# A change to a kernel

A Trainium2 kernel in raw Bass. Each change is traced through the code before it is run; then its result is given, and at the end why.

## The inputs

From the reference program:

~~~python
kernel_name = 'mk_conv_seq_d1_conv_nhwc64_566d78'
_drawn_inputs = setup_inputs
def setup_inputs(seed: int = 0):
    np.random.seed(seed)
    _w = jnp.asarray
    def _rec_inputs():
        import jax
        import jax.numpy as jnp
        _gk = jax.random.key(seed)
        x = 7.22e-05 + 1 * jax.random.normal(jax.random.fold_in(_gk, 1), (8, 128, 128, 64), jnp.float32)
        return x
    x = _rec_inputs()
    def _L0_conv_setup():
        import jax, jax.numpy as jnp
        import numpy as np
        KR = 3
        def _neighborhood(x):
            B, H, W, C = x.shape
            xp = jnp.pad(x, ((0, 0), (1, 1), (1, 1), (0, 0)))
            views = [xp[:, 1 + i:1 + i + H, 1 + j:1 + j + W, :] for i in (-1, 0, 1) for j in (-1, 0, 1)]
            return jnp.stack(views, axis=3)
        def _conv(x, w, b):
            return jax.lax.conv_general_dilated(x, w, window_strides=(1, 1), padding='SAME', dimension_numbers=('NHWC', 'HWIO', 'NHWC')) + b
        key = jax.random.key(seed)
        ks = jax.random.split(key, 10)
        B, H, W, D = (8, 128, 128, 64)
        g = lambda k, shape, fan: jax.random.normal(k, shape, jnp.float32) * np.float32(1.0 / np.sqrt(fan))
        return {'x': jax.random.normal(ks[0], (B, H, W, D), jnp.float32), 'Q_P': g(ks[1], (D, D), D), 'K_P': g(ks[2], (D, D), D), 'V_P': g(ks[3], (D, D), D), 'ff1_kernel': g(ks[4], (3, 3, D, D), 9 * D), 'ff1_bias': jax.random.normal(ks[5], (D,), jnp.float32) * 0.01, 'ff2_kernel': g(ks[6], (3, 3, D, 2 * D), 9 * D), 'ff2_bias': jax.random.normal(ks[7], (2 * D,), jnp.float32) * 0.01, 'ff3_kernel': g(ks[8], (3, 3, 2 * D, D), 9 * 2 * D), 'ff3_bias': jax.random.normal(ks[9], (D,), jnp.float32) * 0.01}
    _L0_conv_all = _L0_conv_setup()
    _L0_conv_in = {k: v for k, v in _L0_conv_all.items() if k in ('Q_P', 'K_P', 'V_P', 'ff1_kernel', 'ff1_bias', 'ff2_kernel', 'ff2_bias', 'ff3_kernel', 'ff3_bias', )}
    del _L0_conv_all
    return {
        "x": x,
        "L0_conv_Q_P": _L0_conv_in["Q_P"],
        "L0_conv_K_P": _L0_conv_in["K_P"],
        "L0_conv_V_P": _L0_conv_in["V_P"],
        "L0_conv_ff1_kernel": _L0_conv_in["ff1_kernel"],
        "L0_conv_ff1_bias": _L0_conv_in["ff1_bias"],
        "L0_conv_ff2_kernel": _L0_conv_in["ff2_kernel"],
        "L0_conv_ff2_bias": _L0_conv_in["ff2_bias"],
        "L0_conv_ff3_kernel": _L0_conv_in["ff3_kernel"],
        "L0_conv_ff3_bias": _L0_conv_in["ff3_bias"],
    }
def setup_inputs(seed=0):
    import zlib
    import numpy as np
    out = dict(_drawn_inputs(seed))
    spreads = {}
    factors = {'L0_conv_ff1_bias': 21.716, 'L0_conv_ff2_bias': 8.0, 'L0_conv_ff3_bias': 8.0}
    for name, (base, spread) in spreads.items():
        noise = np.random.default_rng([zlib.crc32(name.encode()), seed]).standard_normal(out[name].shape)
        drawn = base * np.exp(spread * noise) if base else spread * noise
        out[name] = jnp.asarray(drawn.astype(out[name].dtype))
    for name, factor in factors.items():
        out[name] = (out[name] * factor).astype(out[name].dtype)
    return out
~~~

## The kernel

This version passes the check below. Parts that the changes do not touch are left out, as marked.

~~~python
from contextlib import ExitStack
import concourse.bass as bass
from concourse import mybir
import numpy as np
F32 = mybir.dt.float32
F32R = mybir.dt.float32r
BF16 = mybir.dt.bfloat16
ALU = mybir.AluOpType
ACT = mybir.ActivationFunctionType
AX_X = mybir.AxisListType.X
IMAGES, H, W, C = 8, 128, 128, 64
PAIRS = IMAGES // 2
BAND = 8
BANDS = H // BAND
STEPS = BANDS + 1
ALL_STEPS = PAIRS * STEPS
PATCH = 8
HALO = PATCH + 2
KEYS = HALO * HALO
PATCHES = W // PATCH
GROUP = 4
GROUPS = PATCHES // GROUP
HALF = PATCHES // 2
WP = W + 2
WT = W // 2
RP = BAND // 2
RUN = PAIRS * BANDS
LOADS = RUN + 1
FINAL = RUN + 1
FIRST = 0
DRAIN, LAST = BANDS, BANDS + 1
NEG = -3.0e38
FULL = slice(0, 128)
LOWER, UPPER = slice(0, C), slice(C, 128)
STREAMS = (2, 1, 0, 3)
PARTS = (slice(1, 3), slice(0, 4, 3))
CONV1, CONV3, ODD, EVEN = range(4)
FILLS = 12
ACT_READS, DVE_READS, RELUS = 5, 9, 3
def fill_of(which, j):
    return j if which == CONV3 else 4 + 2 * j + (which == EVEN)
def bank_of(which, j):
    return j if which == CONV3 else 2 * j + (which == EVEN)
V, MIX, ASK = 1, 2, 3
def pairs1(k):
    return (0, 1) if k == DRAIN else (0, RP)
def pairs2(k):
    return (0, 1) if k == DRAIN else (0, RP)
def pairs3(k):
    return (0, 2) if k == LAST else (0, RP)
def pairs(which, k):
    return (pairs1, pairs3, pairs2, pairs2)[which](k)
def new_slots(which, k):
    return {CONV1: 1, ODD: 1, EVEN: 2}[which] if k == DRAIN else RP
def build(nc, x_bands, x_keys, qt2, kt, vbd, w1, w2, w3, b1, b2, b3, window, eye, eye16, out):
    with ExitStack() as ctx:
        def sb(name, shape, dt):
            return ctx.enter_context(nc.sbuf_tensor(name, shape, dt))
        def pb(name, shape):
            return ctx.enter_context(nc.psum_tensor(name, shape, F32))
        def sem(name):
            return ctx.enter_context(nc.semaphore(name))
# ... lines 63 to 65 left out
        v_sb = sb("v_sb", [128, 128], F32)
# ... lines 67 to 69 left out
        w3f = sb("w3f", [128, 4, 4, 128], F32)
        bias = sb("bias", [128, 3], F32)
        window_sb = sb("window_sb", [128, KEYS], BF16)
        eye_sb = sb("eye_sb", [128, 128], F32)
        eye16_sb = sb("eye16_sb", [128, 128], BF16)
# ... lines 75 to 101 left out
        dodd = sb("dodd", [128, RP + 2, 4, 2, WT], F32)
        deven = sb("deven", [128, RP + 1, 4, 2, WT], F32)
        xc_of, xs_of = [xc], [xs]
        for t, lo in ((deven, 1), (dodd, 2)):
            flat = t[:, lo:lo + RP].rearrange("c s m i w -> c (s m i w)")
            xc_of.append(flat[:, 0:HALO * WP].rearrange("c (r w) -> c r w", w=WP))
            xs_of.append(flat[:, HALO * WP:HALO * WP + BAND * W // 2].rearrange("c (r w) -> c r w", w=W // 2))
        d_new = {CONV1: du, ODD: dodd[:, 2:RP + 2], EVEN: deven[:, 1:RP + 1]}
        at = 0
        raws = []
        for slots in (2, 2, 4, 4):
            n = slots * 3 * 128
            raws.append(work[:, at:at + n].rearrange("c (s t n) -> c s t n", s=slots, t=3))
            at += n
        half1 = work[:, at:at + 512].rearrange("c (i s n) -> c i s n", i=2, s=2)
        half2, half3 = (work[:, at + n:at + n + 512].rearrange("c (s n) -> c s n", s=4) for n in (512, 1024))
        w2_mid = dodd[:].rearrange("c s m i w -> c (s m i w)")[:, 0:1024].rearrange("c (m s n) -> c m s n", m=2, s=4)
        conv_banks = pb("conv_banks", [128, 4, 512])
        side_banks = pb("side_banks", [128, 4, 512])
        near_banks, far_banks = side_banks[:, 0:2], side_banks[:, 2:4]
        r_banks, first_banks = conv_banks[:, 2:4], conv_banks[:, 0:2]
        score_banks = (far_banks, near_banks)
        def conv2_bank(which, j):
            return conv_banks[:, bank_of(which, j)] if j < 2 else side_banks[:, 2 * (which == EVEN) + j % 2]
        const_in = sem("const_in")
        w1_in = sem("w1_in")
        w2_in = sem("w2_in")
        w3_in = sem("w3_in")
        w1_stage = [sem(f"w1{i}_stage") for i in range(2)]
        w2_stage = sem("w2_stage")
        w3_stage = sem("w3_stage")
        w1_ready = sem("w1_ready")
        w2_ready = sem("w2_ready")
        w3_ready = sem("w3_ready")
        zeroed = sem("zeroed")
        pool_zeroed = sem("pool_zeroed")
        qk_done = sem("qk_done")
        qk_ready = sem("qk_ready")
        xc_in = sem("xc_in")
        xk_in = sem("xk_in")
        xr_in = sem("xr_in")
        early_in = [sem(f"early{b}_in") for b in (1, 2)]
        first_xk_in = sem("first_xk_in")
        qk_in = sem("qk_in")
# ... lines 146 to 163 left out
        act_read = sem("act_read")
        dve_read = sem("dve_read")
# ... lines 166 to 171 left out
        out_ready = sem("out_ready")
# ... lines 173 to 178 left out
        def schedule(eng, step):
            def pair(p, last=False):
                g0 = p * BANDS
                step(g0 + 1, p, 1, g0 + 2, 0, ASK)
                with eng.Fori(0, (BANDS - 2) // 2 - (2 if last else 0)) as h:
                    for j in range(2):
                        step(g0 + h * 2 + (2 + j), p, 2 + j, g0 + h * 2 + (3 + j), 1 - j, ASK)
# ... lines 186 to 190 left out
            for n, att in enumerate((ASK, MIX, V, 0)):
                G = RUN - 4 + n
                step(G, PAIRS - 1, 2 + n % 2, G + 1, 1 - n % 2, att)
            step(RUN, PAIRS - 1, DRAIN, RUN, 0, 0)
        def filled(G, which, j):
            return G * FILLS + (fill_of(which, j) + 1)
        def act_reads(G, which, behind=0, image=1):
            n = {CONV1: 1 + image, CONV3: 3, ODD: 4, EVEN: 5}[which]
            return G * ACT_READS + (n + ACT_READS - ACT_READS * behind - (2 if G is FINAL else 0))
        def middle_read(G, which, behind=0, image=1):
            n = {CONV1: 1 + image, CONV3: 4, ODD: 6, EVEN: 7}[which]
            return G * DVE_READS + (n + DVE_READS - DVE_READS * behind - (3 if G is FINAL else 0))
        def outer_read(G, which, behind=0):
            n = {CONV1: 3, CONV3: 5, ODD: 8, EVEN: 9}[which]
            return G * DVE_READS + (n + DVE_READS - DVE_READS * behind - (3 if G is FINAL else 0))
        def half1_done(G, k, image):
            return G * 8 + (4 if k == DRAIN else 2 * image + 2)
        def relus(G, which, behind=0):
            return G * RELUS + ({CONV1: 1, ODD: 2, EVEN: 3}[which] - RELUS * behind)
        def parts(G, part, behind=0):
            return G * 2 + (part + 1 + 2 - 2 * behind)
        def carries(k, b):
            return b * 96 - {DRAIN: 0, LAST: 96}.get(k, 48)
        def streams_of(raw, mid):
            return (0, raw[:, :, 0]), (1, mid[:, 0]), (2, mid[:, 1]), (3, raw[:, :, 2])
# ... lines 216 to 224 left out
        def split_weights(engine, wait, raw, wh, wl, mid, stage):
            wait(stage, 3)
            for m, g in streams_of(raw, mid):
                last = engine.tensor_copy(wh[:, m], g)
            last.then_inc(stage, 1)
            wait(stage, 4)
            for m, g in streams_of(raw, mid):
                last = engine.tensor_tensor(wl[:, m], g, wh[:, m].bitcast(F32), ALU.subtract)
            return last
        def whole_weights(engine, wait, raw, wf, half, stage):
            g0, g1, g2 = (raw[:, :, t] for t in range(3))
            engine.tensor_tensor(half, g0, g2, ALU.add).then_inc(stage, 1)
            wait(stage, 1)
            engine.tensor_tensor(wf[:, 1], half, g1, ALU.add)
            engine.tensor_tensor(wf[:, 2], half, g1, ALU.subtract).then_inc(stage, 1)
            wait(stage, 2)
            engine.tensor_copy(wf[:, 0], g0)
            engine.tensor_scalar(wf[:, 3], g2, -1.0, None, ALU.mult)
            return engine.tensor_scalar(wf[:, 1:3], wf[:, 1:3], 0.5, None, ALU.mult)
        @block.sync
        def _(sp):
            def load_xc(b, xc=xc, xc_in=xc_in):
                sp.dma_start(xc[:], x_bands[b]).then_inc(xc_in, 16)
            def load_xs(b, xs=xs, xs_in=xs_in):
                for rows, image in ((LOWER, UPPER), (UPPER, LOWER)):
                    sp.dma_start(xs[rows], x_bands[b][image, 1:1 + BAND, 1 + W // 2:1 + W]).then_inc(xs_in, 16)
            def load_xk(b, xk=xk, xk_in=xk_in):
                sp.dma_start(xk[:], x_keys[b]).then_inc(xk_in, 16)
            def load_xr(b):
                for i in range(2):
                    for odd, rows in ((i, LOWER), (1 - i, UPPER)):
                        sp.dma_start(xr[rows, :, i],
                                     x_bands[b][i * C:i * C + C, 1 + odd:1 + BAND:2, 1:1 + W]).then_inc(xr_in, 16)
            def keep(to, at, par, lo):
                for i, rows, image in ((0, FULL, FULL), (1, LOWER, UPPER), (1, UPPER, LOWER)):
                    sp.dma_start(kept[rows, to, at:at + 2, i],
                                 tf[image, par, lo:lo + 2, i, 1:1 + W]).then_inc(carried, 16)
            def keep_first(to, par):
                keep(to, 2, par, 0)
            def keep_last(to, par):
                keep(to, 0, par, 2)
            load_xc(0)
            load_xs(0)
            sp.dma_start(raws[0], w1).then_inc(w1_in, 16)
            for rows, other in ((LOWER, UPPER), (UPPER, LOWER)):
                sp.dma_start(raws[1][rows], w1[other]).then_inc(w1_in, 16)
            load_xk(0, first_xk, first_xk_in)
            sp.wait_ge(pool_zeroed, 1)
            load_xs(1, xs_of[1], early_in[0])
            load_xc(1, xc_of[1], early_in[0])
            load_xr(0)
            load_xs(2, xs_of[2], early_in[1])
            load_xc(2, xc_of[2], early_in[1])
            load_xk(1)
            sp.dma_start(raws[2], w2).then_inc(w2_in, 16)
            sp.dma_start(raws[3], w3).then_inc(w3_in, 16)
            sp.wait_ge(scores_done, 8)
            load_xs(3)
            load_xc(3)
            sp.wait_ge(t_ready, 1)
            load_xr(1)
            keep_first(1, 0)
            sp.wait_ge(mixed, 4)
            load_xk(2)
            slots = out.rearrange("c g s i w -> c (g s) i w")
            def store(G, p, k):
                lo, hi = pairs3(k)
                sp.wait_ge(out_ready, G + 1)
                first = (G + p) * RP
                if k == 1:
                    to = slots[:, bass.ds(first - RP, 12)].rearrange("c (n s) i w -> c n s i w", s=6)[:, :, 0:2]
                    sp.dma_start(to, sums[CONV3].rearrange("c (n s) i w -> c n s i w", n=2)).then_inc(sent, 16)
                else:
                    sp.dma_start(slots[:, bass.ds(first, hi - lo)], sums[CONV3][:, lo:hi]).then_inc(sent, 16)
            def step(G, p, k, b, par, att):
# ... lines 300 to 311 left out
                sp.wait_ge(tile_done, filled(G, CONV3, 3))
                sp.dma_start(dodd[:, 0:2], dodd[:, RP:RP + 2]).then_inc(v_kept, 16)
                sp.dma_start(deven[:, 0:1], deven[:, RP:RP + 1]).then_inc(v_kept, 16)
                if p is not None:
                    store(G, p, k)
                else:
                    sp.wait_ge(out_ready, G + 1)
                if k != DRAIN:
                    keep_last(k % 2, k % 2)
# ... lines 321 to 337 left out
        def _(pe):
            def await_r(b):
                pe.wait_ge(xc_in, b * 16 - 16)
                pe.wait_ge(xs_in, b * 32 - 32)
            def r_product(b, xc=xc, xs=xs):
                near, far = xc[:, 1:1 + BAND, 1:65], xs[:]
                for n, band, done, swap in ((0, near, r_done[0], False), (1, far, r_done[1], True)):
                    for rows in (LOWER, UPPER):
                        to = (UPPER if rows is LOWER else LOWER) if swap else rows
                        bank = r_banks[to, n].rearrange("c (a r s) -> c a r s", r=PATCH, s=PATCH)
                        nc.tensor.matmul(bank, qk[rows],
                                         band[rows].rearrange("c r (a s) -> c a r s", s=PATCH),
                                         start=True, stop=True).then_inc(done, 1)
            banks = [[both[:, n, 0:GROUP * KEYS].rearrange("q (a n) -> q a n", n=KEYS) for n in range(2)]
                     for both in score_banks]
            def masks(half):
                mask = window_sb[:].rearrange("q (o n) -> q o n", o=1).broadcast_to([128, GROUP, KEYS])
                for n, swap in ((0, False), (1, True)):
                    for rows in (LOWER, UPPER):
                        to = (UPPER if rows is LOWER else LOWER) if swap else rows
                        nc.tensor.matmul(banks[half][n][to], eye16_sb[rows, rows], mask[rows], start=True, stop=False)
            def scores(b, half, xc=xc):
                for a in range(GROUP):
                    for n, swap in ((0, False), (1, True)):
                        patch = half * HALF + n * GROUP + a
                        for rows in (LOWER, UPPER):
                            to = (UPPER if rows is LOWER else LOWER) if swap else rows
                            mm = nc.tensor.matmul(banks[half][n][to, a], rq[rows, patch],
                                                  xc[rows, :, patch * PATCH:patch * PATCH + HALO],
                                                  start=False, stop=a == GROUP - 1)
                            if a == GROUP - 1:
                                mm.then_inc(scores_done, 1)
            def turn(b, half):
                for a in range(HALF):
                    for n, rows in enumerate((LOWER, UPPER)):
                        last = nc.tensor.transpose(score_banks[half][0:KEYS, n, a * C:(a + 1) * C],
                                                   prob[rows, 2 * half + a // GROUP, a % GROUP], eye_sb[rows, rows])
                        if a == HALF - 1:
                            last.then_inc(turned, 1)
            def mix(b, half, banks=far_banks, xk=xk):
                if half == 0 and b is not FIRST:
                    pe.wait_ge(xk_in, b * 16)
                pe.wait_ge(probt_ready, b * 2 + (half + 1))
                for a in range(HALF):
                    patch = half * HALF + a
                    for i, image in enumerate((LOWER, UPPER)):
                        last = nc.tensor.matmul(banks[image, half, a * C:(a + 1) * C], xk[:, patch, image],
                                                probt[:, half, i if a < GROUP else 1 - i, a], start=True, stop=True)
                last.then_inc(mixed, 1)
# ... lines 387 to 404 left out
            def wholes(k, outer, first, ahead=None):
                for i in range(2):
                    for n, m in enumerate((0, 3) if outer else (2, 1)):
                        if ahead and n == i == 1:
                            ahead()
                        for o in ((0,) if k == DRAIN else (0, 1)):
                            tap1(k, i, m, n, FULL, o, o, first and n == 0, n == 1 and (k == DRAIN or not first))
            def quarters(k, outer, first):
                for n, m in enumerate((0, 3) if outer else (2, 1)):
                    for i, rows, o in ((0, LOWER, 0), (0, UPPER, 1), (1, UPPER, 0), (1, LOWER, 1)):
                        if o == 1 or k != DRAIN:
                            tap1(k, i, m, n, rows, o, 1 - o, n == 0 and (first or k == DRAIN), n == 1 and not first)
            def conv3_tile(G, k, j, ahead=None):
                if j == 0:
                    pe.wait_ge(dve_read, middle_read(RUN, EVEN) if G is FINAL else middle_read(G, CONV1, image=0))
                elif j == 1 and G is not FINAL:
                    pe.wait_ge(dve_read, middle_read(G, CONV1))
                elif j == 2 and G is not FINAL:
                    pe.wait_ge(dve_read, outer_read(G, CONV1))
                lo, hi = pairs3(k)
                m, part = STREAMS[j], j // 2
# ... lines 426 to 458 left out
            def begin2(G, k, j, b, att):
                if j == 0:
                    pe.wait_ge(act_read, act_reads(G, CONV3))
                    pe.wait_ge(dve_read, middle_read(G, CONV3))
                    pe.wait_ge(du_high, G * 2 + 1)
                elif j == 1:
                    pe.wait_ge(dve_read, outer_read(G, CONV3))
                elif j == 2:
                    if att == ASK:
# ... lines 468 to 486 left out
            def end2(G, k, j, ahead=None):
                pe.wait_ge(half_done, G * 8 + (2 * j + 2))
                for n, (w, d) in enumerate(((w2h, duh), (w2l, duh), (w2h, dul))):
                    if ahead and n == 2:
                        ahead()
                    odd = tap2(k, ODD, j, LOWER, 1, w, d, False, n == 2)
                    even = tap2(k, EVEN, j, UPPER, 0, w, d, False, n == 2)
                odd.then_inc(tile_done, 1)
                even.then_inc(tile_done, 1)
            pe.wait_ge(qk_in, 32)
            nc.tensor.matmul(near_banks[:, 0, 0:C], qt_sb[:], kt_sb[:], start=True, stop=True).then_inc(qk_done, 1)
            pe.wait_ge(qk_ready, 1)
            pe.wait_ge(xc_in, 16)
            pe.wait_ge(xs_in, 32)
            def masked_scores(b):
                for half in range(2):
                    masks(half)
                    scores(b, half, xc_of[b])
            def turns(b):
                for half in range(2):
                    pe.wait_ge(prob_ready, b * 2 + (half + 1))
                    turn(b, half)
            r_product(0)
            pe.wait_ge(const_in, 16 * 7)
            pe.wait_ge(r_ready, 2)
            masked_scores(0)
            pe.wait_ge(early_in[0], 48)
            r_product(1, xc_of[1], xs_of[1])
            turns(0)
            pe.wait_ge(first_xk_in, 16)
            mix(FIRST, 0, first_banks, first_xk)
            mix(FIRST, 1, first_banks, first_xk)
            pe.wait_ge(probt_ready, 2)
            pe.wait_ge(r_ready, 4)
            masked_scores(1)
            pe.wait_ge(y_ready, 2)
            v_product(0, first_banks)
            pe.wait_ge(early_in[1], 48)
            r_product(2, xc_of[2], xs_of[2])
            turns(1)
            pe.wait_ge(probt_ready, 4)
            pe.wait_ge(r_ready, 6)
            masked_scores(2)
            pe.wait_ge(t_ready, 1)
            mix(1, 0, first_banks)
            mix(1, 1, first_banks)
            pe.wait_ge(w1_ready, 1)
            pe.wait_ge(dt_done, 2)
            pe.wait_ge(y_ready, 4)
            await_r(3)
            def await_next(G, b, att):
                if G is not RUN:
                    pe.wait_ge(dve_read, middle_read(G, EVEN))
                    if att:
                        pe.wait_ge(dt_done, b * 2 + 2)
                    else:
                        pe.wait_ge(t_kept, G * 16 + 32)
                    if att == ASK:
                        await_r(b + 3)
            def await_v(G, b, att):
                if att:
                    pe.wait_ge(dve_read, outer_read(G, EVEN, 1))
                    pe.wait_ge(y_ready, b * 2 + 2)
                if att == ASK:
                    pe.wait_ge(r_ready, b * 2 + 6)
            def await_turn(b, half):
                if half == 0:
                    pe.wait_ge(y_ready, b * 2 + 4)
                pe.wait_ge(prob_ready, b * 2 + (half + 5))
            def values_and_scores(b, att):
                if att:
                    v_product(b)
                if att == ASK:
                    masks(0)
                    scores(b + 2, 0)
                    pe.wait_ge(t_ready, b + 1)
                    pe.sem_inc(phase_begun)
                    masks(1)
                    scores(b + 2, 1)
            def first_step(b):
                G, k = FIRST, 0
                r_product(b + 2)
                wholes(k, False, True)
                quarters(k, False, False)
                pe.wait_ge(r_ready, b * 2 + 6)
                wholes(k, True, True)
                quarters(k, True, False)
                pe.wait_ge(w2_ready, 1)
                for _ in range(4):
                    pe.sem_inc(tile_done)
                turns(2)
                pe.wait_ge(probt_ready, 6)
                values_and_scores(b, ASK)
                for j in range(2):
                    begin2(G, k, j, b, ASK)
                    go_on2(G, k, j)
                for j in range(2):
                    end2(G, k, j)
                pe.wait_ge(exp_done, b * GROUPS + (2 * GROUPS + 2))
                mix(b + 1, 0)
                mix(b + 1, 1)
                pe.wait_ge(y_ready, b * 2 + 4)
                turns(b + 2)
                for j in (2, 3):
                    begin2(G, k, j, b, ASK)
                    go_on2(G, k, j)
                pe.wait_ge(w3_ready, 1)
                end2(G, k, 2)
                end2(G, k, 3, lambda: await_next(G, b, ASK))
            def step(G, k, b, att):
# ... lines 597 to 604 left out
                else:
                    quarters(k, False, True)
                    if att:
                        pe.wait_ge(dve_read, outer_read(G, ODD, 1))
                        pe.wait_ge(y_ready, b * 2 + 2)
                        pe.sem_inc(phase_begun)
                        v_product(b)
                    if att == ASK:
                        pe.wait_ge(dve_read, outer_read(G, EVEN, 1))
                        pe.wait_ge(r_ready, b * 2 + 5)
                        pe.sem_inc(phase_begun)
# ... lines 616 to 652 left out
            def pair(g0, last=False):
                step(g0 + 1, 1, g0 + 2, ASK)
                with pe.Fori(0, BANDS - 2 - (3 if last else 0)) as h:
                    step(g0 + h + 2, 2, g0 + h + 3, ASK)
# ... lines 657 to 667 left out
        def _(act):
            def exps(b, g):
                act.wait_ge(max_done, b * 2 + (g // 2 + 1))
                for a in range(GROUP):
                    last = nc.scalar.activation(prob[:, g, a], score_banks[g // 2][:, g % 2, a * KEYS:(a + 1) * KEYS],
                                                ACT.Exp, bias=negmax[:, g, a:a + 1],
                                                accum_out=expsum[:, g, a:a + 1])
                last.then_inc(exp_done, 1)
            def keep_y(b, half, banks=far_banks):
                act.wait_ge(mixed, b * 2 + (half + 1))
                nc.scalar.copy(y[:, half * HALF:half * HALF + HALF],
                               banks[:, half].rearrange("c (a n) -> c a n", n=C)).then_inc(y_ready, 1)
            def keep_r(b, half):
                act.wait_ge(r_done[half], b * 2 + 2)
                nc.scalar.copy(rq[:, half * HALF:half * HALF + HALF],
                               r_banks[:, half].rearrange("c (a n) -> c a n", n=C)).then_inc(r_ready, 1)
            def keep_turned(b, half):
                act.wait_ge(turned, b * 4 + (2 * half + 2))
                nc.scalar.copy(probt[:, half],
                               score_banks[half][0:KEYS].rearrange("n i (a q) -> n i a q", q=C)).then_inc(probt_ready, 1)
            def keep_u2(G, k, i):
                lo, hi = pairs1(k)
                act.wait_ge(conv1_done, half1_done(G, k, i))
                if i == 0:
                    act.wait_ge(dve_read, middle_read(G, ODD, 1))
                nc.scalar.copy(m2_sb[:, 0, lo:hi, i],
                               conv_banks[:, i, lo * 64:hi * 64].rearrange("c (s w) -> c s w",
                                                                           w=WT)).then_inc(act_read, 1)
            def keep_m2(G, k, which):
                lo, hi = pairs(which, k)
                act.wait_ge(tile_done, filled(G, which, 0))
                if which == CONV3:
                    act.wait_ge(dve_read, middle_read(RUN, EVEN) if G is FINAL else middle_read(G, EVEN, 1))
                else:
                    act.wait_ge(dve_read, middle_read(G, CONV1 if which == ODD else CONV3))
                bank = (conv_banks[:, 0] if which == CONV3 else conv2_bank(which, 0)).rearrange("c (s i w) -> c s i w",
                                                                                                i=2, w=WT)
                nc.scalar.copy(m2_sb[:, which % 2, lo:hi], bank[:, lo:hi]).then_inc(act_read, 1)
            def relu_conv1(G, k):
                act.wait_ge(dve_read, outer_read(G, CONV1))
                act.wait_ge(d_done[CONV1], parts(G, 1, 1))
                lo, hi = pairs1(k)
                to = relued[CONV1]
                rows = LOWER if k == DRAIN else FULL
                if k == DRAIN:
                    nc.scalar.copy(to[UPPER, 0, :, 1:1 + W], zeros[UPPER, 0])
                nc.scalar.activation(
                    to[rows, lo:hi, :, 1:1 + W].rearrange("c s i (w n) -> c n s i w", n=2),
                    sums1[rows, :, lo:hi], ACT.Relu, bias=bias[rows, 0:1]).then_inc(relu_done, 1)
            def relu_conv2(G, k, which, behind=0):
                act.wait_ge(dve_read, outer_read(G, which, behind))
                act.wait_ge(d_done[which], parts(G, 1, 1 + behind))
                lo, hi = pairs2(k)
                to = relued[which]
                if k == DRAIN and which == EVEN:
                    nc.scalar.copy(to[:, 1, :, 1:1 + W], zeros[:, 0])
                nc.scalar.activation(to[:, lo:hi, :, 1:1 + W], sums[which][:, lo:hi], ACT.Relu,
                                     bias=bias[:, 1:2]).then_inc(relu_done, 1)
            def u_high(G, k, part):
                act.wait_ge(d_done[CONV1], parts(G, part))
                if part == 0:
                    act.wait_ge(u_kept, G * 32 + 32)
                streams, n = PARTS[part], new_slots(CONV1, k)
                nc.scalar.copy(duh[:, 1:n + 1, streams], du[:, 0:n, streams]).then_inc(du_high, 1)
            for dst, src in ((qt_sb, qt2), (kt_sb, kt)):
                act.dma_start(dst[:], src).then_inc(qk_in, 16)
            for dst, src in ((window_sb, window), (eye16_sb, eye16), (eye_sb, eye), (v_sb, vbd)):
                act.dma_start(dst[:], src).then_inc(const_in, 16)
            for i, src in enumerate((b1, b2, b3)):
                act.dma_start(bias[:, i:i + 1], src).then_inc(const_in, 16)
            act.wait_ge(zeroed, 1)
            nc.scalar.copy(expinv[:, 0], expsum[:, 0])
            def halves(keep, b, *banks):
                for half in range(2):
                    keep(b, half, *banks)
            def attend(b):
                for g in range(GROUPS):
                    exps(b, g)
            halves(keep_r, 0)
            attend(0)
            halves(keep_r, 1)
            halves(keep_turned, 0)
            halves(keep_y, 0, first_banks)
            attend(1)
            halves(keep_r, 2)
            halves(keep_turned, 1)
            exps(2, 0)
            exps(2, 1)
            halves(keep_y, 1, first_banks)
            halves(keep_r, 3)
            exps(2, 2)
            exps(2, 3)
            act.wait_ge(pool_zeroed, 1)
            act.wait_ge(const_in, 16 * 7)
            def first_step(G, k, b):
                keep_u2(G, k, 0)
                keep_u2(G, k, 1)
                halves(keep_turned, b + 1)
                relu_conv1(G, k)
                keep_m2(G, k, CONV3)
                u_high(G, k, 0)
                attend(b + 2)
                halves(keep_y, b + 1)
                u_high(G, k, 1)
                halves(keep_turned, b + 2)
                keep_m2(G, k, ODD)
                keep_m2(G, k, EVEN)
            def step(G, p, k, b, par, att):
                if p is None:
                    return first_step(G, k, b)
                if att == ASK:
                    keep_r(b + 2, 0)
                    keep_r(b + 2, 1)
                relu_conv2(G, None, ODD, 1)
                relu_conv2(G, None, EVEN, 1)
                keep_u2(G, k, 0)
                keep_u2(G, k, 1)
                if att == ASK:
# ... lines 786 to 810 left out
        def _(dve):
            def max_scores(b, half):
                dve.wait_ge(scores_done, b * 8 + (4 * half + 4))
                nc.vector.tensor_reduce(negmax[:, 2 * half:2 * half + 2],
                                        score_banks[half][:, :, 0:GROUP * KEYS].rearrange("q g (a n) -> q g a n", n=KEYS),
                                        AX_X, ALU.max, negate=True).then_inc(max_done, 1)
            def scale(b, half):
                groups = slice(2 * half, 2 * half + 2)
                dve.wait_ge(exp_done, b * GROUPS + (2 * half + 2))
                nc.vector.reciprocal(expinv[:, groups], expsum[:, groups]).then_inc(inv_done, 1)
                dve.wait_ge(inv_done, b * 2 + (half + 1))
                p = prob[:, groups].rearrange("q g a n -> q (g a) n")
                inv = expinv[:, groups].rearrange("q g (a o) -> q (g a) o", o=1).broadcast_to([128, HALF, KEYS])
                nc.vector.tensor_tensor(p, p, inv, ALU.mult).then_inc(prob_ready, 1)
            def add_x(k, b, par, banks=near_banks):
                dve.wait_ge(v_done, b * 4 + 4)
                dve.wait_ge(xr_in, b * 64 + 64)
                if k is not None:
                    dve.wait_ge(carried, carries(k, b))
                for i in (1, 0):
                    o = tf[:, par, :, i, 1:1 + W].rearrange("c r (a s) -> c r a s", s=PATCH)
                    v = banks[:, i].rearrange("c (a r s) -> c r a s", r=RP, s=PATCH)
                    x = xr[:, :, i].rearrange("c r (a s) -> c r a s", s=PATCH)
                    last = nc.vector.tensor_tensor(o, v, x, ALU.add)
                last.then_inc(t_ready, 1)
            def finish(G, k, b):
                lo, hi = pairs3(k)
                dve.wait_ge(dve_read, outer_read(G, CONV3))
                dve.wait_ge(carried, carries(k, b))
                o = sums[CONV3][:, lo:hi]
                nc.vector.scalar_tensor_tensor(o, o, 0.0, kept[:, k % 2, lo:hi], ALU.max,
                                               ALU.add).then_inc(out_ready, 1)
            def transform(to, src, slots, part, done):
                if part == 0:
                    x1, x2 = (src[:, 0:slots, :, c:c + W - 1:2] for c in (1, 2))
                    nc.vector.tensor_tensor(to[:, 0:slots, 2], x2, x1, ALU.subtract)
                    nc.vector.tensor_tensor(to[:, 0:slots, 1], x1, x2, ALU.add).then_inc(done, 1)
                else:
                    x0, x2 = (src[:, 0:slots, :, c:c + W].rearrange("c s i (w m) -> c m s i w", m=2) for c in (0, 2))
                    outer = to[:, 0:slots, 0:4:3].rearrange("c s m i w -> c m s i w")
                    nc.vector.tensor_tensor(outer, x0, x2, ALU.subtract).then_inc(done, 1)
            def t_inputs(G, b, par, part):
                if part == 0:
                    dve.wait_ge(t_ready, b + 1)
                    if G is not None:
                        dve.wait_ge(t_kept, G * 16 + 32)
                    else:
                        dve.wait_ge(pool_zeroed, 1)
                transform(dt[:, 1:RP + 1], tf[:, par], RP, part, dt_done)
            def u_low(G, k, part):
                dve.wait_ge(du_high, G * 2 + (part + 1))
                streams, n = PARTS[part], new_slots(CONV1, k)
                nc.vector.tensor_tensor(dul[:, 1:n + 1, streams], du[:, 0:n, streams],
                                        duh[:, 1:n + 1, streams].bitcast(F32), ALU.subtract).then_inc(du_low, 1)
            def middle(G, k, which):
                lo, hi = pairs(which, k)
                bank = (conv_banks[:, 1] if which == CONV3 else conv2_bank(which, 1)).rearrange("c (s i w) -> c s i w",
                                                                                                i=2, w=WT)
                m1, m2 = bank[:, lo:hi], m2_sb[:, which % 2, lo:hi]
                left, right = (sums[which][:, lo:hi, :, n::2] for n in range(2))
                dve.wait_ge(act_read, act_reads(G, which))
                dve.wait_ge(tile_done, filled(G, which, 1))
                if which == CONV3:
                    dve.wait_ge(sent, G * 16 + 16)
                if which == CONV3:
                    nc.vector.scalar_tensor_tensor(left, m1, bias[:, 2:3], m2, ALU.add, ALU.add)
                    nc.vector.scalar_tensor_tensor(right, m1, bias[:, 2:3], m2, ALU.add,
                                                   ALU.subtract).then_inc(dve_read, 1)
                else:
                    nc.vector.tensor_tensor(left, m1, m2, ALU.add)
                    nc.vector.tensor_tensor(right, m1, m2, ALU.subtract).then_inc(dve_read, 1)
            def middle1(G, k, i):
                lo, hi = pairs1(k)
                m1 = conv_banks[:, i, 256 + lo * 64:256 + hi * 64].rearrange("c (s w) -> c s w", w=WT)
                m2 = m2_sb[:, 0, lo:hi, i]
                dve.wait_ge(act_read, act_reads(G, CONV1, image=i))
                dve.wait_ge(conv1_done, half1_done(G, k, i))
                nc.vector.tensor_tensor(sums1[:, 0, lo:hi, i], m1, m2, ALU.add)
                nc.vector.tensor_tensor(sums1[:, 1, lo:hi, i], m1, m2, ALU.subtract).then_inc(dve_read, 1)
            def outer1(G, k):
                dve.wait_ge(conv1_done, G * 8 + 8)
                dve.wait_ge(dve_read, middle_read(G, CONV1))
                if k != DRAIN:
                    m03 = conv_banks[:, 2:4].rearrange("c i (s w) -> c s i w", w=WT)
                    both = sums1.rearrange("c n s i w -> c (n s) i w")
                    nc.vector.tensor_tensor(both, m03, both, ALU.add).then_inc(dve_read, 1)
                else:
                    lo, hi = pairs1(k)
                    for n in range(2):
                        m = conv_banks[:, 2:4, n * 256 + lo * 64:n * 256 + hi * 64]
                        last = nc.vector.tensor_tensor(sums1[:, n, lo:hi], m.rearrange("c i (s w) -> c s i w", w=WT),
                                                       sums1[:, n, lo:hi], ALU.add)
                    last.then_inc(dve_read, 1)
            def outer3(G, k):
                lo, hi = pairs3(k)
                dve.wait_ge(tile_done, filled(G, CONV3, 3))
                dve.wait_ge(dve_read, middle_read(G, CONV3))
                for n in range(2):
                    m = conv_banks[:, bank_of(CONV3, 2 + n)].rearrange("c (s i w) -> c s i w", i=2, w=WT)[:, lo:hi]
                    o = sums[CONV3][:, lo:hi, :, n::2]
                    last = nc.vector.tensor_tensor(o, m, o, ALU.add)
                last.then_inc(dve_read, 1)
            def outer(G, k, which, behind=0):
                lo, hi = pairs(which, k)
                m03 = side_banks[:, 2 * (which == EVEN):2 * (which == EVEN) + 2, lo * 128:hi * 128]
                both = sums[which][:, lo:hi].rearrange("c s i (w n) -> c n (s i w)", n=2)
                dve.wait_ge(tile_done, filled(G, which, 3) if not behind else G * FILLS + (fill_of(which, 3) + 1 - FILLS))
                dve.wait_ge(dve_read, middle_read(G, which, behind))
                nc.vector.tensor_tensor(both, m03, both, ALU.add).then_inc(dve_read, 1)
            def inputs(G, k, which, part, behind=0):
                if part == 0:
                    dve.wait_ge(relu_done, relus(G, which, behind))
                    if which != CONV1:
                        dve.wait_ge(v_kept, G * 32 + (32 - 32 * behind))
                transform(d_new[which], relued[which], new_slots(which, k), part, d_done[which])
            for c in (0, WP - 1):
                for t in relued.values():
                    nc.vector.memset(t[:, :, :, c:c + 1], 0.0)
                for i in range(2):
                    nc.vector.memset(tf[:, i, :, :, c:c + 1], 0.0)
            nc.vector.memset(expsum[:], 0.0).then_inc(zeroed, 1)
            dve.wait_ge(qk_done, 1)
            nc.vector.tensor_copy(qk[:], near_banks[:, 0, 0:C]).then_inc(qk_ready, 1)
            def maxima(b):
                max_scores(b, 0)
                max_scores(b, 1)
            def scalings(b):
                scale(b, 0)
                scale(b, 1)
            maxima(0)
            dve.wait_ge(w1_in, 48)
            whole_weights(nc.vector, dve.wait_ge, raws[0], w1f[0], half1[:, 0], w1_stage[0])
            scalings(0)
            whole_weights(nc.vector, dve.wait_ge, raws[1], w1f[1], half1[:, 1], w1_stage[1]).then_inc(w1_ready, 1)
            maxima(1)
            dve.wait_ge(pool_zeroed, 1)
            add_x(None, 0, 0, first_banks)
            for part in range(2):
                t_inputs(None, 0, 0, part)
            scalings(1)
            dve.wait_ge(w2_in, 16)
            combine_weights(nc.vector, dve.wait_ge, raws[2], w2_mid, half2, w2_stage)
            maxima(2)
            split_weights(nc.vector, dve.wait_ge, raws[2], w2h, w2l, w2_mid, w2_stage).then_inc(w2_ready, 1)
            scalings(2)
            def first_step(G, k, b, par):
                middle1(G, k, 0)
                middle1(G, k, 1)
                outer1(G, k)
                dve.wait_ge(w3_ready, 1)
                inputs(G, k, CONV1, 0)
                add_x(k, b, par)
                maxima(b + 2)
                inputs(G, k, CONV1, 1)
                middle(G, k, CONV3)
                outer3(G, k)
                u_low(G, k, 0)
                finish(G, k, b)
                scalings(b + 2)
                t_inputs(G, b, par, 0)
                t_inputs(G, b, par, 1)
                u_low(G, k, 1)
                middle(G, k, ODD)
                middle(G, k, EVEN)
            def step(G, p, k, b, par, att):
                if p is None:
                    return first_step(G, k, b, par)
                outer(G, None, ODD, 1)
                outer(G, None, EVEN, 1)
                if att == ASK:
                    add_x(k, b, par)
                    inputs(G, None, ODD, 0, 1)
                    inputs(G, None, ODD, 1, 1)
                    inputs(G, None, EVEN, 0, 1)
                    middle1(G, k, 0)
                    middle1(G, k, 1)
                    max_scores(b + 2, 0)
                else:
                    inputs(G, None, ODD, 0, 1)
                    inputs(G, None, EVEN, 0, 1)
                    middle1(G, k, 0)
                    middle1(G, k, 1)
                    if att:
                        add_x(k, b, par)
                    inputs(G, None, ODD, 1, 1)
                outer1(G, k)
                if att == ASK:
                    max_scores(b + 2, 1)
                inputs(G, None, EVEN, 1, 1)
                inputs(G, k, CONV1, 0)
                inputs(G, k, CONV1, 1)
                middle(G, k, CONV3)
                if att == ASK:
                    scale(b + 2, 0)
                u_low(G, k, 0)
                if att == ASK:
                    scale(b + 2, 1)
                outer3(G, k)
                u_low(G, k, 1)
                finish(G, k, b)
                if att:
                    t_inputs(G, b, par, 0)
                    t_inputs(G, b, par, 1)
                middle(G, k, ODD)
                middle(G, k, EVEN)
                if k == DRAIN:
                    for which in (ODD, EVEN):
                        outer(G, k, which)
                    for which in (ODD, EVEN):
                        for part in range(2):
                            inputs(G, k, which, part)
            schedule(dve, step)
            middle(FINAL, LAST, CONV3)
            outer3(FINAL, LAST)
            finish(FINAL, LAST, FINAL)
        @block.gpsimd
        def _(pool):
            nc.gpsimd.memset(zeros[:], 0.0)
            nc.gpsimd.memset(zeros16[:], 0.0)
            nc.gpsimd.memset(kept[:, 0], 0.0)
            nc.gpsimd.memset(kept[:, 1, 0:2], 0.0)
            for t in (dt[:, 0:1], duh[:, 0:1].bitcast(F32), dul[:, 0:1].bitcast(F32)):
                nc.gpsimd.memset(t, 0.0)
            for t in (dodd, deven):
                nc.gpsimd.memset(t[:], 0.0)
            for i, (credit, n) in enumerate((
                    (act_read, ACT_READS), (dve_read, DVE_READS), (d_done[CONV1], 2), (d_done[ODD], 2),
                    (d_done[EVEN], 2), (sent, 32), (t_kept, 16), (u_kept, 32), (pool_zeroed, 1))):
                nc.gpsimd.memset(credits[:, i:i + 1], 0.0).then_inc(credit, n)
            pool.wait_ge(w3_in, 16)
            whole_weights(nc.gpsimd, pool.wait_ge, raws[3], w3f, half3, w3_stage).then_inc(w3_ready, 1)
def kernel(**inputs):
    import concourse.bacc as bacc
    from concourse.bass_utils import run_bass_kernel_spmd
    given = {n.removeprefix("L0_conv_"): np.asarray(a) for n, a in inputs.items()}
    f32 = np.float32
    padded = np.zeros((PAIRS, 2, H + 2, WP, C), f32)
    padded[:, :, 1:-1, 1:-1] = given["x"].reshape(2, PAIRS, H, W, C).swapaxes(0, 1)
    x_bands = np.zeros((LOADS, 128, HALO, WP), f32)
    x_keys = np.zeros((LOADS, HALO, HALO, PATCHES, 2, C), f32)
    for n in range(PAIRS * BANDS):
        p, row = n // BANDS, n % BANDS * BAND
        band = padded[p, :, row:row + HALO]
        x_bands[n] = band.transpose(0, 3, 1, 2).reshape(128, HALO, WP)
        for a in range(PATCHES):
            x_keys[n, :, :, a] = band[:, :, a * PATCH:a * PATCH + HALO].transpose(1, 2, 0, 3)
    vbd = np.zeros((128, 128), f32)
    vbd[:C, :C] = vbd[C:, C:] = given["V_P"]
    k1, k2, k3 = (given[f"ff{i}_kernel"] for i in (1, 2, 3))
    w1 = np.zeros((128, 2, 3, 128), f32)
    w2 = np.zeros((128, 4, 3, 128), f32)
    w3 = np.zeros((128, 4, 3, 128), f32)
    for c in range(3):
# ... lines 1064 to 1079 left out
    window = np.full((2, PATCH, PATCH, HALO, HALO), NEG, f32)
# ... lines 1081 to 1084 left out
    data = {
        "x_bands": x_bands,
        "x_keys": x_keys.reshape(LOADS, KEYS, PATCHES, 128),
        "qt2": np.concatenate([given["Q_P"].T, given["Q_P"].T], axis=1),
        "kt": given["K_P"].T,
        "vbd": vbd,
# ... lines 1091 to 1102 left out
    for name, a in data.items():
        arrays[name] = np.ascontiguousarray(a)
        args.append(nc.dram_tensor(name, a.shape, mybir.dt.from_np(a.dtype), kind="ExternalInput").ap())
    out = nc.dram_tensor("out", (128, ALL_STEPS + 1, RP, 2, W), F32, kind="ExternalOutput").ap()
# ... lines 1107 to 1111 left out
~~~

## The check

Each version is built for the chip and then run in the instruction-level simulator with its race detector on. The run must end, and the outputs must be finite and agree with the reference within bounds. A version can fail by a data race, a semaphore race, a deadlock, NaN or inf, wrong values, a read of memory that it has not written, or a refusal by the build. The simulator fills memory that was never written with NaN and refuses most reads of bytes that still belong to an earlier tile.

## Change 1, to the kernel above

~~~diff
--- before.py
+++ after.py
@@ -123,6 +123,7 @@
         score_banks = (far_banks, near_banks)
         def conv2_bank(which, j):
             return conv_banks[:, bank_of(which, j)] if j < 2 else side_banks[:, 2 * (which == EVEN) + j % 2]
+        mask_in = sem("mask_in")
         const_in = sem("const_in")
         w1_in = sem("w1_in")
         w2_in = sem("w2_in")
@@ -265,18 +266,17 @@
                 keep(to, 0, par, 2)
             load_xc(0)
             load_xs(0)
+            load_xc(1, xc_of[1], early_in[0])
+            load_xs(1, xs_of[1], early_in[0])
             sp.dma_start(raws[0], w1).then_inc(w1_in, 16)
             for rows, other in ((LOWER, UPPER), (UPPER, LOWER)):
                 sp.dma_start(raws[1][rows], w1[other]).then_inc(w1_in, 16)
             load_xk(0, first_xk, first_xk_in)
-            sp.wait_ge(pool_zeroed, 1)
-            load_xs(1, xs_of[1], early_in[0])
-            load_xc(1, xc_of[1], early_in[0])
+            load_xc(2, xc_of[2], early_in[1])
+            load_xs(2, xs_of[2], early_in[1])
             load_xr(0)
-            load_xs(2, xs_of[2], early_in[1])
-            load_xc(2, xc_of[2], early_in[1])
+            sp.dma_start(raws[2], w2).then_inc(w2_in, 16)
             load_xk(1)
-            sp.dma_start(raws[2], w2).then_inc(w2_in, 16)
             sp.dma_start(raws[3], w3).then_inc(w3_in, 16)
             sp.wait_ge(scores_done, 8)
             load_xs(3)
@@ -507,11 +507,12 @@
                     pe.wait_ge(prob_ready, b * 2 + (half + 1))
                     turn(b, half)
             r_product(0)
-            pe.wait_ge(const_in, 16 * 7)
+            pe.wait_ge(mask_in, 32)
             pe.wait_ge(r_ready, 2)
             masked_scores(0)
             pe.wait_ge(early_in[0], 48)
             r_product(1, xc_of[1], xs_of[1])
+            pe.wait_ge(const_in, 16 * 5)
             turns(0)
             pe.wait_ge(first_xk_in, 16)
             mix(FIRST, 0, first_banks, first_xk)
@@ -530,10 +531,11 @@
             pe.wait_ge(t_ready, 1)
             mix(1, 0, first_banks)
             mix(1, 1, first_banks)
+            await_r(3)
+            r_product(3)
             pe.wait_ge(w1_ready, 1)
             pe.wait_ge(dt_done, 2)
             pe.wait_ge(y_ready, 4)
-            await_r(3)
             def await_next(G, b, att):
                 if G is not RUN:
                     pe.wait_ge(dve_read, middle_read(G, EVEN))
@@ -565,7 +567,6 @@
                     scores(b + 2, 1)
             def first_step(b):
                 G, k = FIRST, 0
-                r_product(b + 2)
                 wholes(k, False, True)
                 quarters(k, False, False)
                 pe.wait_ge(r_ready, b * 2 + 6)
@@ -731,7 +732,9 @@
                 nc.scalar.copy(duh[:, 1:n + 1, streams], du[:, 0:n, streams]).then_inc(du_high, 1)
             for dst, src in ((qt_sb, qt2), (kt_sb, kt)):
                 act.dma_start(dst[:], src).then_inc(qk_in, 16)
-            for dst, src in ((window_sb, window), (eye16_sb, eye16), (eye_sb, eye), (v_sb, vbd)):
+            for dst, src in ((window_sb, window), (eye16_sb, eye16)):
+                act.dma_start(dst[:], src).then_inc(mask_in, 16)
+            for dst, src in ((eye_sb, eye), (v_sb, vbd)):
                 act.dma_start(dst[:], src).then_inc(const_in, 16)
             for i, src in enumerate((b1, b2, b3)):
                 act.dma_start(bias[:, i:i + 1], src).then_inc(const_in, 16)
@@ -758,13 +761,13 @@
             exps(2, 2)
             exps(2, 3)
             act.wait_ge(pool_zeroed, 1)
-            act.wait_ge(const_in, 16 * 7)
+            act.wait_ge(const_in, 16 * 5)
             def first_step(G, k, b):
                 keep_u2(G, k, 0)
                 keep_u2(G, k, 1)
                 halves(keep_turned, b + 1)
                 relu_conv1(G, k)
-                keep_m2(G, k, CONV3)
+                act.sem_inc(act_read)
                 u_high(G, k, 0)
                 attend(b + 2)
                 halves(keep_y, b + 1)
@@ -953,22 +956,24 @@
             maxima(2)
             split_weights(nc.vector, dve.wait_ge, raws[2], w2h, w2l, w2_mid, w2_stage).then_inc(w2_ready, 1)
             scalings(2)
+            dve.wait_ge(w3_in, 16)
+            whole_weights(nc.vector, dve.wait_ge, raws[3], w3f, half3, w3_stage).then_inc(w3_ready, 1)
             def first_step(G, k, b, par):
                 middle1(G, k, 0)
                 middle1(G, k, 1)
                 outer1(G, k)
-                dve.wait_ge(w3_ready, 1)
+                dve.wait_ge(dve_read, outer_read(G, CONV1))
+                for _ in range(2):
+                    dve.sem_inc(dve_read)
+                dve.sem_inc(out_ready)
                 inputs(G, k, CONV1, 0)
                 add_x(k, b, par)
+                u_low(G, k, 0)
                 maxima(b + 2)
                 inputs(G, k, CONV1, 1)
-                middle(G, k, CONV3)
-                outer3(G, k)
-                u_low(G, k, 0)
-                finish(G, k, b)
-                scalings(b + 2)
                 t_inputs(G, b, par, 0)
                 t_inputs(G, b, par, 1)
+                scalings(b + 2)
                 u_low(G, k, 1)
                 middle(G, k, ODD)
                 middle(G, k, EVEN)
@@ -986,10 +991,14 @@
                     middle1(G, k, 1)
                     max_scores(b + 2, 0)
                 else:
+                    if k == DRAIN:
+                        middle1(G, k, 0)
+                        middle1(G, k, 1)
                     inputs(G, None, ODD, 0, 1)
                     inputs(G, None, EVEN, 0, 1)
-                    middle1(G, k, 0)
-                    middle1(G, k, 1)
+                    if k != DRAIN:
+                        middle1(G, k, 0)
+                        middle1(G, k, 1)
                     if att:
                         add_x(k, b, par)
                     inputs(G, None, ODD, 1, 1)
@@ -1031,14 +1040,10 @@
             nc.gpsimd.memset(kept[:, 1, 0:2], 0.0)
             for t in (dt[:, 0:1], duh[:, 0:1].bitcast(F32), dul[:, 0:1].bitcast(F32)):
                 nc.gpsimd.memset(t, 0.0)
-            for t in (dodd, deven):
-                nc.gpsimd.memset(t[:], 0.0)
             for i, (credit, n) in enumerate((
                     (act_read, ACT_READS), (dve_read, DVE_READS), (d_done[CONV1], 2), (d_done[ODD], 2),
                     (d_done[EVEN], 2), (sent, 32), (t_kept, 16), (u_kept, 32), (pool_zeroed, 1))):
                 nc.gpsimd.memset(credits[:, i:i + 1], 0.0).then_inc(credit, n)
-            pool.wait_ge(w3_in, 16)
-            whole_weights(nc.gpsimd, pool.wait_ge, raws[3], w3f, half3, w3_stage).then_inc(w3_ready, 1)
 def kernel(**inputs):
     import concourse.bacc as bacc
     from concourse.bass_utils import run_bass_kernel_spmd
~~~

### Trace

1. Hunks in order.
 - New semaphore `mask_in`.
 - SP: loads of bands 1 and 2 (into the `deven` and `dodd` overlays) move up; `sp.wait_ge(pool_zeroed, 1)` goes; `raws[2]` is loaded before `load_xk(1)`.
 - PE: `const_in` 112 becomes `mask_in` 32 and later `const_in` 80.
 - PE: `await_r(3)` and `r_product(3)` move before the `w1_ready` wait, the latter out of `first_step`.
 - ACT: constant loads are split 2 + 5; the later wait is 80.
 - ACT `first_step`: `keep_m2(CONV3)` becomes `act.sem_inc(act_read)`.
 - DVE: `whole_weights` for `w3f` is added; in `first_step`, `middle`, `outer3` and `finish` become bare increments, and `u_low`, `t_inputs` and `scalings` are reordered.
 - DVE drain: `middle1` precedes the even and odd `inputs`.
 - Pool: memsets of `dodd` and `deven` and the `w3f` work go.

2. Constants. `window` and `eye16` give `mask_in` 2 × 16 = 32. `eye`, `vbd` and three biases give `const_in` 5 × 16 = 80. `masks` reads only the first two; `turn` reads `eye_sb` after the 80 wait; `v_product` comes later still. Counts agree.

3. Early loads. `early_in[0]` gets one `xc` and two `xs` DMAs, 48, and PE waits for 48; the same holds for `early_in[1]`. The dropped `pool_zeroed` wait ordered these writes after the `deven`/`dodd` memsets, which are gone. It also ordered SP after the `kept` memsets. `keep_last(0, 0)` writes `kept[:, 0, 0:2]`, which Pool clears. SP waits `t_ready` 1 before then, and DVE's `add_x(None, ...)` follows `dve.wait_ge(pool_zeroed, 1)`. Ordered. `keep_first(1, 0)` writes `kept[:, 1, 2:4]`, disjoint from the cleared `0:2`.

4. Moved `r_product(3)`. It writes `conv_banks[:, 2:4]`. The last reader is `keep_r(2)`, and PE has passed `pe.wait_ge(r_ready, 6)`. Its inputs: `await_r(3)` asks `xc_in` 32 and `xs_in` 64, which SP supplies after `scores_done` 8, already produced by band 0. `wholes(k, True, True)` reuses these banks after `r_ready` 8. No cycle and no overwrite.

5. Bare increments in step 0. Could `act.sem_inc(act_read)` pass an unfinished `keep_u2`? `relu_conv1` first waits `dve_read` 9 + 3 = 12, which needs both `middle1`, the second of which waited `act_read` 5 + 2 = 7. So the increment gives 8 = `act_reads(0, CONV3)`. On DVE the two increments follow a wait for 12 and give 13 and 14, the values of `middle_read` and `outer_read` for CONV3. `out_ready` becomes 1. PE's `begin2` may thus reuse the conv banks only after `outer1`. A sequencer increment proves no completion of prior work, as the Trainium skill's PSUM page says, and the explicit waits are what supply it here.

6. `w3f` on DVE. `raws[3]` is awaited by `w3_in` 16; stage values 1 and 2 are each awaited, so `half3` and `wf[:, 1:3]` are read after they land. The last instruction raises `w3_ready`; PE waits it in `first_step`. All operands are SBUF and use DVE operations already used for `w1f`.

7. Reorder in DVE `first_step`. `u_low(0)` needs `du_high` 1; ACT reaches `u_high(0)` before `attend(3)`, after `d_done` 3 from `inputs(CONV1, 0)`. `maxima(3)` needs PE scores, which need `t_ready` 2 from the earlier `add_x`. `scalings(3)` needs `attend(3)`, which needs those maxima. `u_low(1)` needs `u_high(1)`, behind `keep_y(2)`, behind PE's `mix(2)`, which comes after the tiles of part 0. No cycle in the printed lines; `begin2` and `go_on2` are partly unseen.

8. Drain. `middle1` awaits `conv1_done` G·8 + 4 and `act_read`. `conv3_tile` j = 0 waits `middle_read(G, CONV1, image=0)`, so it comes behind `middle1` in any case. `inputs` raises no `dve_read`, so counter order is kept. Closed on the printed lines.

9. The removed memsets: who now writes all of `dodd` and `deven` before a read? One slot is 4·2·64 = 512 fp32. `flat` for `dodd` covers slots 2..5, 2048 elements. `xc` fills 10·130 = 1300 and `xs` fills 8·64 = 512, together 0..1811. Elements 1812..2047 get nothing. `w2_mid` fills `dodd` slots 0 and 1 only. For `deven`, slots 1..4 have the same 236-element gap, at the end of slot 4; slot 0 is unwritten too.

10. Is the gap read before a transform fills it? SP's step runs `sp.dma_start(dodd[:, 0:2], dodd[:, RP:RP + 2])` and the `deven` copy without a condition; the following `if p is not None: store(...)` with its `else` shows that the first step, with p None, reaches them. At G = 0 the wait is `tile_done` 4, from PE's four bare increments. The source `dodd` slots 4..5 are flat 1024..2047, including 1812..2047. The source `deven` slot 4 is flat 1536..2047, with the same gap.

11. Could an earlier writer close it? `inputs(G, None, ODD, 0, 1)` at G = 1 waits `v_kept` G·32 + 32 − 32 = 32, that is, both of these copies. So the first transform into the slots is forced after the copies. DVE's opening memsets touch `relued`, `tf` and `expsum`; Pool now clears only `zeros`, `kept`, `dt`, `duh`, `dul` and credits. Lines 300 to 311 are left out, so an unseen write there cannot be judged, but the diff adds none. Before the change the full memset supplied zeros there.

12. Consequence. Unwritten bytes, filled with NaN, are copied to `dodd` slot 1 (streams 2 and 3) and `deven` slot 0. Step 1 with k = 1 stores its sums in two pieces, the first at `first - RP` = 0, ahead of the first image. That piece previously took finite leftovers of x. The conv3 taps are unseen, so whether NaN reaches valid rows is open; the read of unwritten memory occurs already at the copy.

13. Weighing. Waits, counts and bank reuse close. The fault is the G = 0 carry copy over a gap that only the deleted memset wrote, forced on every schedule. The forecast is a read of never-written memory, with NaN on the way as its nearest alternative label.

Verdict before the run: it reads memory that it has not written, or goes out of bounds (chance of passing: 19 in 100).

### Result

The version read memory that it had not written, or went out of bounds.

~~~text
RuntimeError: Attempt to read data for sbuf tensor dodd (id: 44) accessed memory that's partially uninitialized
~~~

## Trying a fix

Steps 9 to 12 found it: `dodd` in the message is the source of the first step's carry copy, unwritten at flat 1812 to 2047. `deven` has the same gap. Pool should zero only those 236 elements in each, before `pool_zeroed`, because the early loads own the rest.

~~~diff
--- before.py
+++ after.py
@@ -1041,4 +1041,7 @@
             for t in (dt[:, 0:1], duh[:, 0:1].bitcast(F32), dul[:, 0:1].bitcast(F32)):
                 nc.gpsimd.memset(t, 0.0)
+            for t, lo in ((deven, 1), (dodd, 2)):
+                flat = t[:, lo:lo + RP].rearrange("c s m i w -> c (s m i w)")
+                nc.gpsimd.memset(flat[:, HALO * WP + BAND * W // 2:RP * 8 * WT], 0.0)
             for i, (credit, n) in enumerate((
                     (act_read, ACT_READS), (dve_read, DVE_READS), (d_done[CONV1], 2), (d_done[ODD], 2),
~~~

The memsets cover 1812 to 2047, disjoint from the unguarded early loads. SP reaches the carry copies behind `t_ready` 1, which DVE raises after `pool_zeroed`, so the zeros land first. The copies then fill `dodd` slots 0 and 1 and `deven` slot 0 with finite data. No count or space changes. The main risk is a second fault in the reordered first or drain step, where some lines are left out. Chance of passing: 84 in 100.

The patched version passed the check.

The pass confirms that clearing the two tails before the copies cures the unwritten read; the patched version was not run on a chip. It gives up nothing of change 1's early loads: only 236 elements per buffer are cleared. The cause's "the early loads own the rest" holds for the four overlaid slots alone: `w2_mid` fills `dodd` slots 0 and 1, and the carry copy itself first writes `deven` slot 0. The `deven` memset was not tested alone.

## Why change 1 failed

The rule is the stated check's: a copy may read only bytes that something has written, even where its values serve as filler. Before change 1, `nc.gpsimd.memset(t[:], 0.0)` wrote both buffers whole, and `sp.wait_ge(pool_zeroed, 1)` put the loads after it.

A chip would copy whatever SBUF held; whether a kept output row uses it rests on left-out taps and host code, so harm there is unclear and not run.

The trace in hindsight. Steps 9 to 11 decided it: the gap, the copy at G = 0, and the first transform held back until `v_kept` reaches 32. Step 11 is false in "Pool now clears only `zeros`, `kept`, `dt`, `duh`, `dul` and credits": it also clears `zeros16`, which does not touch the gap. Steps 7, 8 and 10 to 12 leaned partly on left-out lines. The failing run settles that no unseen line fills the whole `dodd` gap before it is read; whether NaN would reach valid rows, step 12's open point, no run settles. The `deven` gap was named too, and the patched version clears it. The pass agrees with the waits closed in steps 2 to 8, which the patch leaves as they were.

To carry over. When a change deletes a whole-buffer memset because loads overlay the buffer, add up the elements that the overlays write and compare them with every early copy that reads the buffer by its own shape, including first-trip carries whose values look unused.
